# A change to a kernel

A Trainium2 kernel in raw Bass. Each change is traced through the code before it is run; then its result is given, and at the end why.

## The inputs

From the reference program:

~~~python
kernel_name = 'mk_xattn_seq_d4_seqx_r2_28bf42'
~~~

The reference program's inputs, by name, type and shape:

~~~text
x: float32 [4, 1024, 512]
ctx_2048: float32 [4, 64, 1024]
mask_S_fk1: float32 [1024]
mask_S_fk0: float32 [1024]
L0_xattn_wq: float32 [512, 512]
L0_xattn_wk: float32 [1024, 128]
L0_xattn_wv: float32 [1024, 128]
L0_xattn_wo: float32 [512, 512]
L0_xattn_norm_w: float32 [512]
L1_xattn_Wq: float32 [512, 1024]
L1_xattn_Wk: float32 [1024, 1024]
L1_xattn_Wv: float32 [1024, 1024]
L1_xattn_Wo: float32 [1024, 512]
L1_xattn_bo: float32 [512]
L1_xattn_token_indices_A: int32 [2]
L1_xattn_token_indices_B: int32 [2]
L2_xattn_wq: float32 [512, 512]
L2_xattn_wk: float32 [1024, 128]
L2_xattn_wv: float32 [1024, 128]
L2_xattn_wo: float32 [512, 512]
L2_xattn_norm_w: float32 [512]
L3_xattn_Wq: float32 [512, 1024]
L3_xattn_Wk: float32 [1024, 1024]
L3_xattn_Wv: float32 [1024, 1024]
L3_xattn_Wo: float32 [1024, 512]
L3_xattn_bo: float32 [512]
L3_xattn_token_indices_A: int32 [2]
L3_xattn_token_indices_B: int32 [2]
~~~

## The kernel

This version passes the check below. Parts that the changes do not touch are left out, as marked.

~~~python
from contextlib import ExitStack
import numpy as np
import concourse.bass as bass
from concourse import mybir
F32 = mybir.dt.float32
F32R = mybir.dt.float32r
I32 = mybir.dt.int32
ALU = mybir.AluOpType
ACT = mybir.ActivationFunctionType
AX_X = mybir.AxisListType.X
P = 128
BATCH = 4
TOKENS = 1024
D = 512
DC = D // P
KEYS = 64
CTX = 1024
CC = CTX // P
HEADS = 16
KVH = 4
HD_G = D // HEADS
HK = HEADS * KEYS
KC = HK // P
BLK = 512
NBLK = TOKENS // BLK
TT = BLK // P
HALF = 512
HH = HALF // KEYS
STEPS = 8
PAIRS = 2
ITS = PAIRS * BATCH
G_SCALE = float(np.float32(1.0) / np.sqrt(np.float32(HD_G)))
M_SCALE = 0.125
SUPPRESS = 20.0
EPS = 1e-5
AUX = TT * NBLK * KEYS + DC
def bass_cross_attention_stack(nc, xT, ctxT, wkvM, wkvG, wqG, woG, wqM, woM, normw, bo, masks, idx, xs):
    ctx = ExitStack()
    with ctx:
        def sb(name, shape, dt=F32):
            return ctx.enter_context(nc.sbuf_tensor(name, shape, dt))
        def sem(name):
            return ctx.enter_context(nc.semaphore(name))
        sFM = nc.dram_tensor("s_fm", (PAIRS, KC, DC, P, BATCH, P), F32, kind="Internal").ap()
        sFN = nc.dram_tensor("s_fn", (PAIRS, KC, BATCH // 2, 2, P, D), F32, kind="Internal").ap()
        sKG = nc.dram_tensor("s_kg", (PAIRS, BATCH, 2, P, KEYS), F32, kind="Internal").ap()
        sVG = nc.dram_tensor("s_vg", (PAIRS, BATCH, KEYS, P), F32, kind="Internal").ap()
        sAux = nc.dram_tensor("s_aux", (PAIRS, P, AUX), F32, kind="Internal").ap()
        foldM = sb("foldM", [P, 2, DC, HK], F32R)
        foldN = sb("foldN", [P, 2, KC, D], F32R)
        qT = foldM[:, :, :, HALF:HK]
        oT = foldN[:, :, KC - 2:KC, :]
        X = [sb(f"x{b}", [P, DC, BLK]) for b in range(NBLK)]
        xhl = sb("xhl", [P, 2, DC, BLK], F32R)
        xqhl = sb("xqhl", [P, 2, 2, BLK], F32R)
        xsq = sb("xsq", [P, 2, BLK])
        sqsum = sb("sqsum", [P, BLK])
        prob = [sb(f"prob{b}", [P, TT, HK]) for b in range(2)]
        pT = sb("pT", [P, 2, 2, BLK], F32R)
        pF = sb("pF", [P, 2, BLK])
        kG = sb("kG", [P, 2, HK], F32R)
        vG = sb("vG", [P, KC, P])
        wqo = sb("wqo", [P, 2, DC, D], F32R)
        wraw = sb("wraw", [P, DC, D])
        ring = sb("ring", [P, 4, BLK])
        spare = sb("spare", [P, BLK])
        aux = sb("aux", [P, AUX])
        ident = sb("ident", [P, P])
# ... lines 69 to 78 left out
        bias = aux[:, 0:TT * NBLK * KEYS].rearrange("p (t k) -> p t k", k=KEYS)
        bout = aux[:, TT * NBLK * KEYS:AUX]
        def bank(name):
            return ctx.enter_context(nc.psum_tensor(name, [P, 512], F32))
        OB = [bank(f"OB{c}") for c in range(4)]
        TB = bank("TB")
        MX = bank("MX")
        SB = [bank(f"SB{i}") for i in range(2)]
        FB = [OB[2], OB[3], TB, MX]
        names = ("ctx_in cx_hi cx_lo w_hi w_lo made taken g_hi kv_hi f_hi f_lo folded ev_a ev_d "
                 "ld_w ws_scaled ws_hi ws_lo c_in c_norm "
                 "c_made c_f c_eq c_m1 c_m2 c_m3 c_both c_sel c_scale bias_a bias_b aux_st zero idented ld_vg "
                 "ld_kg ld_x0 ld_x1 ld_aux stored0 stored1 scores copied biased maxed evac "
                 "exped hsummed summed normed trans prodd pt_hi pt_lo mixed ot_hi ot_lo outd xnew xb_hi xb_lo_p xb_lo_d "
                 "qchunk qd q_hi q_lo x_hi x_lo x_sq rmsd sq_added powd invd fold_hi fa_lo fb_lo").split()
        S = {n: sem("s_" + n) for n in names}
        w_in = [sem(f"s_w_in{i}") for i in range(4)]
        f_in = [sem(f"s_f_in{i}") for i in range(4)]
        f_st = [sem(f"s_f_st{i}") for i in range(2)]
        wg_in = [sem(f"s_wg_in{i}") for i in range(2)]
        g_st = [sem(f"s_g_st{i}") for i in range(PAIRS)]
        ld_ring = [sem(f"s_ld_ring{i}") for i in range(4)]
        block = ctx.enter_context(nc.Block())
        cx = prob[0][:, 0:2, :].rearrange("p a (b n) -> p (a b) n", n=BATCH * KEYS)
        w32 = [prob[1][:, s, :].rearrange("p (c m) -> p c m", c=CC) for s in range(4)]
        wG = X[0][:, :, :].rearrange("p a n -> p (a n)").rearrange("p (s c m) -> p s c m", s=2, c=CC)
        cxhl = xhl[:, :, :, :].rearrange("p s a (b n) -> p s (a b) n", n=BATCH * KEYS)
        flatN = foldN[:, :, :, :].rearrange("p s c n -> p (s c n)")
        whl = [flatN[:, i * 2048:(i + 1) * 2048].rearrange("p (s c m) -> p s c m", s=2, c=CC) for i in range(4)]
        f32 = [X[1][:, i, :] for i in range(4)]
        fhl = [pT[:, i, :, :] for i in range(2)]
        kv = [foldM[:, :, i, 0:BATCH * KEYS] for i in range(2)]
        stK = [xqhl[:, lp, 0, :].rearrange("p (s n) -> p s n", s=2) for lp in range(PAIRS)]
        stV = [pF[:, lp, 0:2 * P].rearrange("p (h n) -> p h n", h=2) for lp in range(PAIRS)]
        kG4 = kG[:, :, :].rearrange("p s (j n) -> p s j n", j=KVH)
        cst = sqsum[:, 0:64]
        idxi = small[:, 56:64].bitcast(I32)
        GROUP = 3
        MASKED = 2 * PAIRS * KC
        AFTER = 3
        EARLY = MASKED - STEPS
        ALL = PAIRS * GROUP + MASKED
        def g_step(lp, i):
            return i if lp == 0 else GROUP + (AFTER + i + 1) + i
        def m_step(n):
            return GROUP + n + min(max(n - AFTER, 0), GROUP)
        def staged(n):
            if n % 2 == 0:
                return ring if n < 8 else X[0]
            if n < EARLY:
                return prob[0][:, 2:4, :].rearrange("p a (o n) -> p (a o) n", n=BLK)
            return wraw
        def own(n, i, r):
            if n // KC % 2 == 0:
                flat = staged(n)[:, 2 * i:2 * i + 2, :].rearrange("p o (b h k) -> p (o b) h k", b=BATCH, h=2)
                return flat[:, :, r, :], FB[2 * i + r][:, :].rearrange("p (ob k) -> p ob k", k=KEYS)
            return staged(n)[:, 2 * i + r, :], FB[2 * i + r][:, :]
        def t_bank(ph, t):
            return MX if ph in (0, 3) and t % 2 else TB
        def fold_part(i, part):
            if i < 8:
                return foldM[:, part, i % 4, (i // 4) * HALF:(i // 4 + 1) * HALF]
            return foldN[:, part, i - 8, :]
        @block.sync
        def _(sp):
            sp.dma_start(cx, ctxT).then_inc(S["ctx_in"], 16)
            for n in range(2):
                sp.dma_start(wG[:, n], wkvG[0, n]).then_inc(wg_in[n], 16)
            def w_load(n):
                if n >= 4:
                    sp.wait_ge(S["w_lo"], n - 3)
                sp.dma_start(w32[n % 4], wkvM[n]).then_inc(w_in[n % 4], 16)
            def f_load(n):
                if n >= 4:
                    sp.wait_ge(S["f_lo"], n - 3)
                src = (wqM if n // KC % 2 == 0 else woM)[n // (2 * KC), n % KC]
                sp.dma_start(f32[n % 4], src).then_inc(f_in[n % 4], 16)
            def f_store(n):
                lp, t = n // (2 * KC), n % KC
                for i in range(2):
                    sp.wait_ge(S["ev_a"], 2 * n + i + 1)
                    sp.wait_ge(S["ev_d"], 2 * n + i + 1)
                    if n // KC % 2 == 0:
                        dst = sFM[lp, t, 2 * i:2 * i + 2].rearrange("o p b n -> p o (b n)")
                    else:
                        dst = sFN[lp, t, i].rearrange("r p d -> p r d")
                    sp.dma_start(dst, staged(n)[:, 2 * i:2 * i + 2, :]).then_inc(f_st[n % 2], 16)
            def g_store(lp, i):
                sp.wait_ge(S["taken"], g_step(lp, i) + 1)
                if i == 0:
                    for b in range(BATCH):
                        sp.dma_start(sKG[lp, b].rearrange("s p k -> p s k"),
                                     stK[lp][:, :, b * KEYS:(b + 1) * KEYS].bitcast(F32)).then_inc(g_st[lp], 16)
                else:
                    sp.dma_start(sVG[lp, 2 * (i - 1):2 * i].rearrange("b k n -> (b k) n"),
                                 stV[lp][:, i - 1]).then_inc(g_st[lp], 16)
            def kg_load(it):
                for r in range(4):
                    sp.dma_start(kG4[32 * r:32 * r + 32, :, :, KEYS * r:KEYS * (r + 1)].bitcast(F32),
                                 sKG.rearrange("l b s (j d) k -> (l b) d s j k", d=HD_G)[it]).then_inc(S["ld_kg"], 16)
            def vg_load(it):
                for a in range(2):
                    for odd in range(2):
                        col = HD_G * (2 * odd + a)
                        sp.dma_start(vG[64 * a:64 * a + 64, odd::2, col:col + HD_G],
                                     sVG.rearrange("l b k (g d) -> (l b) k g d", d=HD_G)[it]).then_inc(S["ld_vg"], 16)
            for n in range(4):
                w_load(n)
                if n < 2:
# ... lines 188 to 191 left out
            sp.dma_start(cst[:, 0:16], masks).then_inc(S["c_in"], 16)
            sp.dma_start(cst[:, 24:32], bo).then_inc(S["c_in"], 16)
            for n in range(4, MASKED + 9):
                if n < MASKED:
                    w_load(n)
                if n == 5:
                    for i in range(GROUP):
                        g_store(0, i)
                    for i in range(2):
                        sp.dma_start(wG[:, i], wkvG[1, i]).then_inc(wg_in[i], 16)
                    f_load(2)
                    f_load(3)
                if 0 <= n - 12 < GROUP:
                    g_store(1, n - 12)
                if n >= 9:
                    f_store(n - 9)
                if 4 <= n - 3 < MASKED:
                    f_load(n - 3)
                if n == 11:
                    sp.dma_start(wraw[:, :, :], wqG[0]).then_inc(S["ld_w"], 16)
                if n == 19:
                    sp.wait_ge(S["zero"], 2)
                    for i in range(PAIRS):
                        sp.wait_ge(g_st[i], (BATCH + 2) * 16)
                    kg_load(0)
                if n == 21:
                    vg_load(0)
                if n == 20:
                    sp.wait_ge(f_st[0], 4 * 32)
                if 20 <= n < 20 + DC:
                    sp.dma_start(ring[:, n - 20, :], xT[0, 0, :, n - 20, :]).then_inc(ld_ring[n - 20], 16)
                if n == MASKED:
                    for c in range(DC):
                        sp.wait_ge(S["x_lo"], c + 1)
                        sp.wait_ge(S["x_sq"], c + 1)
                        sp.dma_start(ring[:, c, :], xT[0, 1, :, c, :]).then_inc(ld_ring[c], 16)
            sp.wait_ge(f_st[1], 16 * 32)
            sp.wait_ge(S["ws_lo"], DC)
            sp.dma_start(wraw[:, :, :], woG[0]).then_inc(S["ld_w"], 16)
            sp.wait_ge(f_st[0], 16 * 32)
            sp.dma_start(X[0][:, :, :], xT[0, 0]).then_inc(S["ld_x0"], 16)
            def body(it, lp, first, last):
                b = it - BATCH * lp
                nxt = (it + 1) // BATCH
                def x_of(blk):
                    return xs[it, blk] if lp else xT[it, blk]
                def ring_load(slot, src, *waits):
                    for name, count in waits:
                        sp.wait_ge(S[name], count)
                    sp.dma_start(ring[:, slot, :], src).then_inc(ld_ring[slot], 16)
                def half(hf, c):
                    return sFM[lp, 4 * hf:4 * hf + 4, c, :, b, :].rearrange("t p n -> p t n")
                def half_load(hf, c, *waits):
                    for name, count in waits:
                        sp.wait_ge(S[name], count)
                    sp.dma_start(ring[:, c, :].rearrange("p (t n) -> p t n", t=4), half(hf, c)).then_inc(ld_ring[c], 16)
                if not first:
                    sp.wait_ge(S["scores"], 32 * it - 16)
                    kg_load(it)
                    for c in range(DC):
                        ring_load(c, x_of(0)[:, c, :], ("fb_lo", 12 * it + c - 3))
                    vg_load(it)
                    sp.wait_ge(S["ws_lo"], 8 * it + 4)
                    sp.dma_start(wraw[:, :, :], woG[lp]).then_inc(S["ld_w"], 16)
                    for c in range(DC):
                        half_load(0, c, ("x_lo", 8 * it + c + 1), ("x_sq", 8 * it + c + 1))
                    sp.wait_ge(S["stored0"], 16 * it)
                    sp.dma_start(X[0][:, :, :], x_of(0)).then_inc(S["ld_x0"], 16)
                    for c in range(DC):
                        ring_load(c, x_of(1)[:, c, :], ("fa_lo", 4 * it + c + 1))
                else:
                    for c in range(DC):
                        half_load(0, c, ("x_lo", c + 5), ("x_sq", c + 5))
                if first:
                    sp.wait_ge(S["aux_st"], 2 * 16)
                else:
                    sp.wait_ge(S["xnew"], 16 * it)
                sp.dma_start(aux[:, :], sAux[lp]).then_inc(S["ld_aux"], 16)
                if not first:
                    sp.wait_ge(S["stored1"], 16 * it)
                sp.dma_start(X[1][:, :, :], x_of(1)).then_inc(S["ld_x1"], 16)
                for c in range(DC):
                    if first:
                        half_load(1, c, ("fa_lo", c + 1))
                    else:
                        half_load(1, c, ("x_lo", 8 * it + c + 5), ("x_sq", 8 * it + c + 5))
                if not last:
                    sp.wait_ge(S["ws_lo"], 8 * it + 8)
                    sp.dma_start(wraw[:, :, :], wqG[nxt]).then_inc(S["ld_w"], 16)
                for t in range(KC):
                    sp.wait_ge(S["fb_lo"], 12 * it + t + 1)
                    for r in range(2):
                        sp.dma_start(ring[64 * r:64 * r + 64, t % 4, :],
                                     sFN[lp, t, b // 2, r, 64 * (b % 2):64 * (b % 2) + 64, :]).then_inc(ld_ring[t % 4], 16)
            for it in range(ITS):
                body(it, it // BATCH, it == 0, it == ITS - 1)
            sp.wait_ge(S["stored0"], 16 * ITS)
            sp.wait_ge(S["stored1"], 16 * (ITS - 1 + DC))
        @block.tensor
        def _(pe):
            def three(out, a_hi, a_lo, b_hi, b_lo, start, stop):
                pe.matmul(out, a_hi, b_hi, start=start, stop=False)
                pe.matmul(out, a_hi, b_lo, start=False, stop=False)
                return pe.matmul(out, a_lo, b_hi, start=False, stop=stop)
            pe.wait_ge(S["ctx_in"], 16)
            def g_made(lp, i):
                step = g_step(lp, i)
                if step >= 2:
                    pe.wait_ge(S["taken"], step - 1)
                if i < 2:
                    pe.wait_ge(wg_in[i], 16 * (lp + 1))
                for c in range(CC):
                    if i == 0:
                        last = pe.matmul(OB[step % 2][:, 0:BATCH * KEYS], wG[:, 0, c, :], cx[:, c, :],
                                         start=(c == 0), stop=(c == CC - 1))
                    else:
                        last = pe.matmul(OB[step % 2][:, 0:P], cx[:, c, (i - 1) * P:i * P], wG[:, 1, c, :],
                                         start=(c == 0), stop=(c == CC - 1))
                last.then_inc(S["made"], 1)
            def m_made(n):
                step = m_step(n)
                pe.wait_ge(S["taken"], step - 1)
                if n == 0:
                    pe.wait_ge(S["cx_lo"], 2)
                if n == EARLY:
                    pe.wait_ge(S["q_lo"], 4)
                pe.wait_ge(S["w_lo"], n + 1)
                for c in range(CC):
                    last = three(OB[step % 2][:, 0:BATCH * KEYS], whl[n % 4][:, 0, c, :], whl[n % 4][:, 1, c, :],
                                 cxhl[:, 0, c, :], cxhl[:, 1, c, :], c == 0, c == CC - 1)
                last.then_inc(S["made"], 1)
            def folding(n):
                pe.wait_ge(S["taken"], m_step(n) + 1)
                pe.wait_ge(S["f_lo"], n + 1)
                w, x = fhl[n % 2], kv[n % 2]
                parts = ((0, 0), (0, 1), (1, 0))
                for i in range(2):
                    if n > 0:
                        pe.wait_ge(S["ev_a"], 2 * n + i - 1)
                        pe.wait_ge(S["ev_d"], 2 * n + i - 1)
                    for a in range(2 if n // KC % 2 == 0 else 1):
                        for m, (p, q) in enumerate(parts):
                            for r in range(2):
# ... lines 335 to 339 left out
                                else:
                                    last = pe.matmul(FB[2 * i + r][:, :], x[rows, p, i * P:(i + 1) * P], w[rows, q, :],
                                                     start=(m == 0), stop=(m == 2))
                    last.then_inc(S["folded"], 1)
            for i in range(GROUP):
                g_made(0, i)
# ... lines 346 to 353 left out
            def q_bound(it, ph, first):
                k = 4 * it + ph
                a = 2 * it + ph
                for c in range(DC):
# ... lines 358 to 364 left out
                    if ph == 0:
                        pe.wait_ge(S["ws_lo"], 8 * it + c + 1)
                    pe.wait_ge(S["x_lo"], 4 * a + c + 1)
                    for j in range(4):
                        if c == 0 and first:
                            if j == 0:
                                pe.wait_ge(S["taken"], ALL if ph else ALL - STEPS)
                            elif j == 2:
                                pe.wait_ge(S["ev_a"], (2 * MASKED if ph else 2 * EARLY) - 1)
                            elif j == 3:
                                pe.wait_ge(S["ev_d"], (2 * MASKED if ph else 2 * EARLY) - 1)
                        elif c == 0:
                            pe.wait_ge(S["xnew"], 4 * (k - 2) + j + 1)
# ... lines 378 to 391 left out
            def transposes(it, ph, t, first, tail=False):
# ... lines 393 to 395 left out
                if first and ph == 1 and t == 0:
                    pe.wait_ge(S["ev_a"], 2 * MASKED)
                elif ph == 3 and t == 1:
                    pe.wait_ge(S["ot_lo"], 8 * it + 8)
# ... lines 400 to 411 left out
            def open_out(it, ph, c, tail=False):
                k = 4 * it + ph
                if ph < 2 and not tail:
                    pe.wait_ge(S["q_lo"], 4 * (2 * it + ph) + c + 1)
                else:
                    pe.wait_ge(S["xnew"], 4 * (k - 2) + c + 1)
# ... lines 418 to 430 left out
            def mixing(it, ph, j, first):
                k = 4 * it + ph
                pe.wait_ge(S["pt_hi"], 8 * (k - 1) + 2 * j + 2)
                if j == 0:
                    pe.wait_ge(S["ld_vg"], 64 * (it + 1))
                    if first and ph == 1:
                        pe.wait_ge(S["ev_d"], 2 * MASKED)
                if j > 0 or ph == 2:
                    pe.wait_ge(S["ot_lo"], 4 * (2 * it + ph - 1) + j)
# ... lines 440 to 443 left out
            def out_part(it, ph, j, part):
                a = 2 * it + ph - 1
                pe.wait_ge(S["ot_lo"], 4 * a + j + 1)
                if ph == 1 and part == 0:
                    pe.wait_ge(S["ws_lo"], 8 * it + 4 + j + 1)
                for c in (2 * part, 2 * part + 1):
                    if j == 0:
                        open_out(it, ph, c)
                    last = three(OB[c][:, :], wqo[:, 0, j, c * P:(c + 1) * P], wqo[:, 1, j, c * P:(c + 1) * P],
                                 oT[:, 0, j % 2, :], oT[:, 1, j % 2, :], j == 0, j == 3)
                    if j == 3:
                        last.then_inc(S["outd"], 1)
            def scores(it, ph, u, first):
# ... lines 457 to 472 left out
                if ph < 2:
                    a = 2 * it + ph
                    if u == 0:
                        pe.wait_ge(S["ld_kg"], 64 * (it + 1))
                    for i in range(2):
                        j = 2 * hf + i
# ... lines 479 to 494 left out
            def grouped_first(it):
                for u in range(STEPS):
                    scores(it, 0, u, True)
                    m_made(EARLY + u)
                    if u > 0:
                        folding(EARLY + u - 1)
                folding(MASKED - 1)
            def grouped_masked(it, tail=False):
                for u in range(STEPS):
                    if u % 2 == 0 and u > 0:
                        transposes(it, 0, u, False, tail)
                        transposes(it, 0, u + 1, False, tail)
                    if u > 0:
                        product(it, 0, u - 1, False, tail)
                    if not tail:
                        scores(it, 0, u, False)
                product(it, 0, KC - 1, False, tail)
# ... lines 512 to 555 left out
            def body(it, first):
                q_bound(it, 0, first)
                if first:
                    grouped_first(it)
                else:
                    grouped_masked(it)
                q_bound(it, 1, first)
                grouped_grouped(it, first)
                masked_grouped(it, first)
                masked_masked(it, first)
# ... lines 566 to 570 left out
        def _(act):
            def w_hi(n):
                act.wait_ge(w_in[n % 4], 16 * (n // 4 + 1))
                if n >= 4:
                    act.wait_ge(S["made"], m_step(n - 4) + 1)
                act.activation(whl[n % 4][:, 0], w32[n % 4], ACT.Copy).then_inc(S["w_hi"], 1)
            def f_hi(n):
                act.wait_ge(f_in[n % 4], 16 * (n // 4 + 1))
                if n >= 2:
                    act.wait_ge(S["folded"], 2 * (n - 1))
                act.activation(fhl[n % 2][:, 0, :], f32[n % 4], ACT.Copy).then_inc(S["f_hi"], 1)
            def kv_hi(n):
                act.wait_ge(S["made"], m_step(n) + 1)
                if n >= 2:
                    act.wait_ge(S["folded"], 2 * (n - 1))
                act.activation(kv[n % 2][:, 0, :], OB[m_step(n) % 2][:, 0:BATCH * KEYS], ACT.Copy).then_inc(S["kv_hi"], 1)
            def taken_out(n):
                for i in range(2):
                    act.wait_ge(S["folded"], 2 * n + i + 1)
                    if n >= 2 and i == 0:
                        act.wait_ge(f_st[n % 2], 32 * (n // 2))
                    if n == EARLY + 1 and i == 0:
                        act.wait_ge(S["ws_lo"], DC)
                    to, out = own(n, i, 0)
                    act.activation(to, out, ACT.Copy).then_inc(S["ev_a"], 1)
            def x_hi(it, ph, c, first):
                a = 2 * it + ph
                act.wait_ge(ld_ring[c], 16 * (8 * it + (ph + 1 if first else 2 * ph + 1)))
                if not (first and ph == 0 and c < 2):
                    act.wait_ge(S["qchunk"], 4 * a + c - 1)
                act.activation(xqhl[:, 0, c % 2, :], ring[:, c, :], ACT.Copy).then_inc(S["x_hi"], 1)
                if c >= 2:
                    act.wait_ge(S["sq_added"], 3 * a + 1)
                elif not (first and ph == 0):
                    act.wait_ge(S["sq_added"], 3 * a - 1 + c)
                act.activation(xsq[:, c % 2, :], ring[:, c, :], ACT.Square).then_inc(S["x_sq"], 1)
            def ws_hi(it, i):
                c = i % DC
                if i < DC:
                    act.wait_ge(S["ws_scaled"], 4 * it + c + 1)
                else:
                    if c == 0:
                        act.wait_ge(S["ld_w"], 32 * (it + 1))
                    if c < DC - 1:
                        act.wait_ge(S["qchunk"], 4 * (2 * it + 1) + c + 1)
                act.activation(wqo[:, 0, c, :], wraw[:, c, :], ACT.Copy).then_inc(S["ws_hi"], 1)
            def g_hi(lp):
                step = g_step(lp, 0)
                act.wait_ge(S["made"], step + 1)
                act.activation(stK[lp][:, 0], OB[step % 2][:, 0:BATCH * KEYS], ACT.Copy).then_inc(S["g_hi"], 1)
            act.wait_ge(S["ctx_in"], 16)
            for h in range(2):
                act.activation(cxhl[:, 0, 4 * h:4 * h + 4, :], cx[:, 4 * h:4 * h + 4, :], ACT.Copy).then_inc(S["cx_hi"], 1)
            for n in range(2):
                w_hi(n)
            g_hi(0)
            for n in range(2, 4):
                w_hi(n)
            f_hi(0)
            for n in range(EARLY):
                kv_hi(n)
                if n == AFTER:
                    g_hi(1)
                w_hi(n + 4)
                if n > 0:
                    taken_out(n - 1)
                f_hi(n + 1)
                if 12 <= n < 12 + DC:
                    ws_hi(0, n - 12)
                if n == 20:
                    for i in range(PAIRS):
                        act.wait_ge(g_st[i], (BATCH + 2) * 16)
                    act.wait_ge(S["bias_b"], PAIRS)
                    x_hi(0, 0, 0, True)
                    x_hi(0, 0, 1, True)
            taken_out(EARLY - 1)
            def exp(it, ph, u):
                k = 4 * it + ph
                act.wait_ge(S["evac"], 8 * k + u + 1)
                own = prob[ph % 2][:, u % 4, (u // 4) * HALF:(u // 4 + 1) * HALF]
                if ph < 2:
                    if u == 0:
                        act.wait_ge(S["invd"], 2 * it + ph + 1)
                    act.activation(own, own, ACT.Exp, scale=inv[ph][:, u % 4:u % 4 + 1]).then_inc(S["exped"], 1)
                else:
                    act.activation(own, own, ACT.Exp).then_inc(S["exped"], 1)
            def q_hi(a):
                for j in range(4):
                    act.wait_ge(S["qd"], 4 * a + j + 1)
                    act.activation(qT[:, 0, j, :], OB[j][:, :], ACT.Copy).then_inc(S["q_hi"], 1)
            def copied(it, ph, u):
                act.wait_ge(S["scores"], 8 * (4 * it + ph) + u + 1)
                act.activation(prob[ph][:, u % 4, (u // 4) * HALF:(u // 4 + 1) * HALF], SB[u % 2][:, :],
                               ACT.Copy).then_inc(S["copied"], 1)
            def pt_hi(it, ph, t):
                act.wait_ge(S["trans"], 8 * (4 * it + ph - 1) + t + 1)
                if ph in (0, 3) and t in (3, 5, 7):
                    act.wait_ge(S["prodd"], 3 * (2 * it - (ph == 0)) + t // 2)
                to = pT[:, t % 2, 0, :] if ph in (0, 3) else pF[:, t % 2, :]
                act.activation(to, t_bank(ph, t)[:, :], ACT.Copy).then_inc(S["pt_hi"], 1)
            def ot_hi(a, j):
                act.wait_ge(S["mixed"], 4 * a + j + 1)
                act.activation(oT[:, 0, j % 2, :], MX[:, :], ACT.Copy).then_inc(S["ot_hi"], 1)
            def part_hi(it, i, first):
                if i < 4:
                    act.wait_ge(ld_ring[i % 4], 16 * (8 * it + (3 if first else 2)))
                else:
                    act.wait_ge(ld_ring[i % 4], 16 * (8 * it + 2 * (1 + i // 4)))
                act.activation(fold_part(i, 0), ring[:, i % 4, :], ACT.Copy).then_inc(S["fold_hi"], 1)
            def xb_hi(it, ph):
                k = 4 * it + ph
                for c in range(DC):
                    act.wait_ge(S["xnew"], 4 * (k - 1) + c + 1)
                    act.activation(xhl[:, 0, c, :], X[ph - 1][:, c, :], ACT.Copy).then_inc(S["xb_hi"], 1)
            def store(it, blk):
                act.wait_ge(S["xnew"], 16 * it + 4 * (3 + blk))
                act.dma_start(xs[it + BATCH, blk], X[blk][:, :, :]).then_inc(S[f"stored{blk}"], 16)
            def body(it, first, last):
                if not first:
# ... lines 690 to 700 left out
                for u in range(STEPS):
                    if not first and u >= 2:
                        pt_hi(it, 0, u)
                    if not first and u == 1:
                        store(it - 1, 0)
                    if u == 6:
                        x_hi(it, 1, 0, first)
                        x_hi(it, 1, 1, first)
                    if first and u == 0:
                        act.wait_ge(f_st[1], 32 * EARLY // 2)
                    copied(it, 0, u)
                    if u > 0:
                        exp(it, 0, u - 1)
                    if not first and u < 4:
                        part_hi(it, u, first)
                    if first:
                        kv_hi(EARLY + u)
                        if EARLY + u + 4 < MASKED:
                            w_hi(EARLY + u + 4)
                        if u > 0:
                            taken_out(EARLY + u - 1)
                        if EARLY + u + 1 < MASKED:
                            f_hi(EARLY + u + 1)
                exp(it, 0, STEPS - 1)
                if first:
                    taken_out(MASKED - 1)
                x_hi(it, 1, 2, first)
                pt_hi(it, 1, 0)
                ws_hi(it, DC)
                x_hi(it, 1, 3, first)
                pt_hi(it, 1, 1)
                ws_hi(it, DC + 1)
                ot_hi(2 * it, 0)
                pt_hi(it, 1, 2)
                ws_hi(it, DC + 2)
                if not first:
                    store(it - 1, 1)
# ... lines 738 to 793 left out
            for c in range(DC):
                act.wait_ge(S["xnew"], 16 * ITS - 4 + c + 1)
                act.dma_start(xs[ITS - 1 + BATCH, 1, :, c, :], X[1][:, c, :]).then_inc(S["stored1"], 16)
        @block.vector
        def _(dve):
            def lo_part(out, psum, hi):
                return dve.tensor_tensor(out, psum, hi.bitcast(F32), ALU.subtract)
            dve.memset(gscale, G_SCALE).then_inc(S["idented"], 1)
            dve.memset(ones, 1.0).then_inc(S["idented"], 1)
            dve.memset(small[:, 12:16], -0.5).then_inc(S["idented"], 1)
            dve.memset(kG[:, :, :].bitcast(F32), 0.0).then_inc(S["zero"], 1)
            dve.memset(vG[:, :, :], 0.0).then_inc(S["zero"], 1)
            def w_lo(n):
                dve.wait_ge(S["w_hi"], n + 1)
                lo_part(whl[n % 4][:, 1], w32[n % 4], whl[n % 4][:, 0]).then_inc(S["w_lo"], 1)
            def f_lo(n):
                dve.wait_ge(S["f_hi"], n + 1)
                lo_part(fhl[n % 2][:, 1, :], f32[n % 4], fhl[n % 2][:, 0, :]).then_inc(S["f_lo"], 1)
            def g_out(lp, i):
                bank = OB[g_step(lp, i) % 2]
                if i == 0:
                    dve.wait_ge(S["g_hi"], lp + 1)
                    lo_part(stK[lp][:, 1], bank[:, 0:BATCH * KEYS], stK[lp][:, 0]).then_inc(S["taken"], 1)
                else:
                    dve.wait_ge(S["made"], g_step(lp, i) + 1)
                    dve.tensor_copy(stV[lp][:, i - 1], bank[:, 0:P]).then_inc(S["taken"], 1)
            def kv_lo(n):
                dve.wait_ge(S["kv_hi"], n + 1)
                lo_part(kv[n % 2][:, 1, :], OB[m_step(n) % 2][:, 0:BATCH * KEYS], kv[n % 2][:, 0, :]).then_inc(S["taken"], 1)
            def taken_out(n):
                for i in range(2):
                    dve.wait_ge(S["folded"], 2 * n + i + 1)
                    if n >= 2 and i == 0:
                        dve.wait_ge(f_st[n % 2], 32 * (n // 2))
                    if n == EARLY + 1 and i == 0:
                        dve.wait_ge(S["ws_lo"], DC)
                    to, out = own(n, i, 1)
                    dve.tensor_copy(to, out).then_inc(S["ev_d"], 1)
            for h in range(2):
                dve.wait_ge(S["cx_hi"], h + 1)
                lo_part(cxhl[:, 1, 4 * h:4 * h + 4, :], cx[:, 4 * h:4 * h + 4, :], cxhl[:, 0, 4 * h:4 * h + 4, :]
                        ).then_inc(S["cx_lo"], 1)
            for n in range(2):
                w_lo(n)
            for i in range(GROUP):
                g_out(0, i)
            for n in range(2, 4):
                w_lo(n)
            f_lo(0)
            for n in range(EARLY):
                kv_lo(n)
                if 0 <= n - AFTER < GROUP:
                    g_out(1, n - AFTER)
                w_lo(n + 4)
                if n > 0:
                    taken_out(n - 1)
                f_lo(n + 1)
            taken_out(EARLY - 1)
            def pt_lo(it, ph, t):
                dve.wait_ge(S["pt_hi"], 8 * (4 * it + ph - 1) + t + 1)
                lo_part(pT[:, t % 2, 1, :], t_bank(ph, t)[:, :], pT[:, t % 2, 0, :]).then_inc(S["pt_lo"], 1)
            def ot_lo(a, j):
                dve.wait_ge(S["ot_hi"], 4 * a + j + 1)
                lo_part(oT[:, 1, j % 2, :], MX[:, :], oT[:, 0, j % 2, :]).then_inc(S["ot_lo"], 1)
            def part_lo(it, i):
                dve.wait_ge(S["fold_hi"], 16 * it + i + 1)
                lo_part(fold_part(i, 1), ring[:, i % 4, :], fold_part(i, 0)).then_inc(S["fa_lo"], 1)
            def q_lo(it, ph):
                a = 2 * it + ph
                for j in range(4):
                    if j == 3:
                        dve.wait_ge(S["qchunk"], 4 * a + 4)
                        dve.tensor_scalar(inv[ph], SB[1][:, 0:TT], 1.0 / D, EPS, ALU.mult, ALU.add
                                          ).then_inc(S["rmsd"], 1)
                    dve.wait_ge(S["q_hi"], 4 * a + j + 1)
                    lo_part(qT[:, 1, j, :], OB[j][:, :], qT[:, 0, j, :]).then_inc(S["q_lo"], 1)
# ... lines 870 to 891 left out
            def sums(it, ph, u, first):
                k = 4 * it + ph
                dve.wait_ge(S["exped"], 8 * k + u + 1)
                own = prob[ph % 2][:, u % 4, (u // 4) * HALF:(u // 4 + 1) * HALF].rearrange("p (h k) -> p h k", k=KEYS)
                if not (first and ph == 0 and u < 2):
                    dve.wait_ge(S["summed"], 8 * k + u - 1)
                dve.reduce_sum(hsum[u % 2], own, AX_X).then_inc(S["hsummed"], 1)
                dve.wait_ge(S["hsummed"], 8 * k + u + 1)
                if not (first and ph == 0 and u < 2):
                    dve.wait_ge(S["normed"], 8 * k + u - 1)
                dve.reciprocal(rsum[u % 2], hsum[u % 2]).then_inc(S["summed"], 1)
# ... lines 903 to 914 left out
            def xb_lo(it, ph):
                for c in (2, 3):
                    dve.wait_ge(S["xb_hi"], 4 * (2 * it + ph - 1) + c + 1)
                    lo_part(xhl[:, 1, c, :], X[ph - 1][:, c, :], xhl[:, 0, c, :]).then_inc(S["xb_lo_d"], 1)
# ... lines 919 to 993 left out
        def _(pool):
# ... lines 995 to 1001 left out
            def ws_scale(it, c, lp):
                if c == 0:
                    pool.wait_ge(S["ld_w"], 32 * it + 16)
                pool.tensor_tensor(wraw[:, c, :], wraw[:, c, :],
                                   norms[:, 4 * lp + c:4 * lp + c + 1].broadcast_to([P, D]), ALU.mult
                                   ).then_inc(S["ws_scaled"], 1)
            def ws_lo(it, i):
                c = i % DC
                pool.wait_ge(S["ws_hi"], 8 * it + i + 1)
                pool.tensor_tensor(wqo[:, 1, c, :], wraw[:, c, :], wqo[:, 0, c, :].bitcast(F32), ALU.subtract
                                   ).then_inc(S["ws_lo"], 1)
            keys = xsq[:, 0, 0:2 * KEYS].rearrange("p (w k) -> p w k", w=2)
            sel = [xsq[:, 1, i * KEYS:(i + 1) * KEYS] for i in range(8)]
# ... lines 1015 to 1072 left out
            def less_max(it, ph, u):
                own = prob[ph % 2][:, u % 4, (u // 4) * HALF:(u // 4 + 1) * HALF].rearrange("p (h k) -> p h k", k=KEYS)
                pool.wait_ge(S["maxed"], 8 * (4 * it + ph) + u + 1)
                pool.tensor_tensor(own, own, hmax[u % 2].unsqueeze(2).broadcast_to([P, HH, KEYS]), ALU.subtract
                                   ).then_inc(S["evac"], 1)
            def norm(it, ph, u):
                own = prob[ph % 2][:, u % 4, (u // 4) * HALF:(u // 4 + 1) * HALF].rearrange("p (h k) -> p h k", k=KEYS)
                pool.wait_ge(S["summed"], 8 * (4 * it + ph) + u + 1)
                pool.tensor_tensor(own, own, rsum[u % 2].unsqueeze(2).broadcast_to([P, HH, KEYS]), ALU.mult
                                   ).then_inc(S["normed"], 1)
# ... lines 1083 to 1099 left out
            def part_lo(it, i):
                pool.wait_ge(S["fold_hi"], 16 * it + i + 1)
                pool.tensor_tensor(fold_part(i, 1), ring[:, i % 4, :], fold_part(i, 0).bitcast(F32), ALU.subtract
                                   ).then_inc(S["fb_lo"], 1)
            def xb_lo(it, ph):
                for c in (0, 1):
                    pool.wait_ge(S["xb_hi"], 4 * (2 * it + ph - 1) + c + 1)
                    pool.tensor_tensor(xhl[:, 1, c, :], X[ph - 1][:, c, :], xhl[:, 0, c, :].bitcast(F32),
                                       ALU.subtract).then_inc(S["xb_lo_p"], 1)
            def inverse(it, ph):
                a = 2 * it + ph
                pool.wait_ge(S["rmsd"], a + 1)
                pool.tensor_tensor(inv[ph], inv[ph], mhalf, ALU.pow).then_inc(S["powd"], 1)
                pool.wait_ge(S["powd"], a + 2)
                pool.tensor_tensor(inv[ph], inv[ph], gscale, ALU.mult).then_inc(S["invd"], 1)
            def body(it, first, nxt):
                x_lo(it, 0, 0, first)
                x_lo(it, 0, 1, first)
                if not first:
                    norm(it - 1, 3, STEPS - 3)
                x_lo(it, 0, 2, first)
                x_lo(it, 0, 3, first)
                if not first:
                    norm(it - 1, 3, STEPS - 2)
                    norm(it - 1, 3, STEPS - 1)
                inverse(it, 0)
                for u in range(STEPS):
                    if u == STEPS - 1:
                        x_lo(it, 1, 0, first)
                        x_lo(it, 1, 1, first)
                    less_max(it, 0, u)
                    if u > 0:
                        norm(it, 0, u - 1)
                x_lo(it, 1, 2, first)
                norm(it, 0, STEPS - 1)
                x_lo(it, 1, 3, first)
                for i in range(DC - 1):
                    ws_lo(it, DC + i)
                inverse(it, 1)
                for u in range(STEPS):
                    less_max(it, 1, u)
                    if 0 < u < STEPS - 1:
                        norm(it, 1, u - 1)
                    if u == 0:
                        ws_lo(it, 2 * DC - 1)
                xb_lo(it, 1)
                norm(it, 1, STEPS - 2)
                norm(it, 1, STEPS - 1)
                for u in range(STEPS - 2):
                    if u < 2:
                        part_lo(it, 4 + 2 * u)
                        part_lo(it, 5 + 2 * u)
                    else:
                        part_lo(it, 6 + u)
                        if nxt is not None:
                            ws_scale(it + 1, u - 2, nxt)
                    norm(it, 2, u)
                xb_lo(it, 2)
                norm(it, 2, STEPS - 2)
                norm(it, 2, STEPS - 1)
                for u in range(STEPS - 2):
                    if u < 4:
                        part_lo(it, 12 + u)
                    if u >= 2 and nxt is not None:
                        ws_lo(it + 1, u - 2)
                    if u < STEPS - 3:
                        norm(it, 3, u)
# ... lines 1167 to 1171 left out
def _chunked(w):
    return w.reshape(-1, P, w.shape[1]).transpose(1, 0, 2)
def kernel(**inputs):
# ... lines 1175 to 1197 left out
    for name, a in data.items():
        a = _np.ascontiguousarray(a)
        arrays[f"in_{name}_dram"] = a
        args.append(nc.dram_tensor(f"in_{name}_dram", a.shape, _mybir.dt.from_np(a.dtype), kind="ExternalInput").ap())
    shape = (ITS + BATCH, NBLK, P, DC, BLK)
    args.append(nc.dram_tensor("out_0_dram", shape, _mybir.dt.float32, kind="ExternalOutput").ap())
# ... lines 1204 to 1208 left out
~~~

## The check

Each version is built for the chip and then run in the instruction-level simulator with its race detector on. The run must end, and the outputs must be finite and agree with the reference within bounds. A version can fail by a data race, a semaphore race, a deadlock, NaN or inf, wrong values, a read of memory that it has not written, or a refusal by the build. The simulator fills memory that was never written with NaN and refuses most reads of bytes that still belong to an earlier tile. The race detector takes semaphore waits and drains, with what follows from them, as order. Queue order serves between TensorE's matmuls and transposes, except in the row-tile case below; on another engine it does not order a compute instruction's write after an earlier compute instruction's read, whatever the distance. It also counts as data races, when nothing orders them, two engines on one PSUM bank and 32-partition quadrant, reads included; two matmuls from different row tiles of one tiling mode into one bank and quadrant; and two Pool instructions in which different Q7 cores both read or both write the same 16 partitions, the cores being counted from each operand's start partition. A wait on an engine's compute instruction covers its earlier compute instructions. Most reads of SBUF or PSUM bytes last written under another tensor's name are refused, padding included.

## Change 1, to the kernel above

~~~diff
--- before.py
+++ after.py
@@ -43,7 +43,7 @@
             return ctx.enter_context(nc.semaphore(name))
         sFM = nc.dram_tensor("s_fm", (PAIRS, KC, DC, P, BATCH, P), F32, kind="Internal").ap()
         sFN = nc.dram_tensor("s_fn", (PAIRS, KC, BATCH // 2, 2, P, D), F32, kind="Internal").ap()
-        sKG = nc.dram_tensor("s_kg", (PAIRS, BATCH, 2, P, KEYS), F32, kind="Internal").ap()
+        sKG = nc.dram_tensor("s_kg", (PAIRS, P, 2, BATCH, KEYS), F32, kind="Internal").ap()
         sVG = nc.dram_tensor("s_vg", (PAIRS, BATCH, KEYS, P), F32, kind="Internal").ap()
         sAux = nc.dram_tensor("s_aux", (PAIRS, P, AUX), F32, kind="Internal").ap()
         foldM = sb("foldM", [P, 2, DC, HK], F32R)
@@ -94,7 +94,7 @@
         S = {n: sem("s_" + n) for n in names}
         w_in = [sem(f"s_w_in{i}") for i in range(4)]
         f_in = [sem(f"s_f_in{i}") for i in range(4)]
-        f_st = [sem(f"s_f_st{i}") for i in range(2)]
+        f_st = [sem(f"s_f_st{i}") for i in range(6)]
         wg_in = [sem(f"s_wg_in{i}") for i in range(2)]
         g_st = [sem(f"s_g_st{i}") for i in range(PAIRS)]
         ld_ring = [sem(f"s_ld_ring{i}") for i in range(4)]
@@ -122,12 +122,17 @@
             return i if lp == 0 else GROUP + (AFTER + i + 1) + i
         def m_step(n):
             return GROUP + n + min(max(n - AFTER, 0), GROUP)
+        lower = prob[0][:, 0:2, :].rearrange("p a (o n) -> p (a o) n", n=BLK)
+        upper = prob[0][:, 2:4, :].rearrange("p a (o n) -> p (a o) n", n=BLK)
+        STAGES = (ring, lower, upper, X[0], wraw, X[1])
+        HOME = ((0, 2, 4, 0, 2, 4, 0, 2) + (3, 1, 0, 2) * 2 + (3, 1, 2) * 2 + (3, 1)
+                + (4, 3, 4, 3, 4, 3, 5, 3))
         def staged(n):
-            if n % 2 == 0:
-                return ring if n < 8 else X[0]
-            if n < EARLY:
-                return prob[0][:, 2:4, :].rearrange("p a (o n) -> p (a o) n", n=BLK)
-            return wraw
+            return STAGES[HOME[n]]
+        def uses(n):
+            return HOME[:n].count(HOME[n])
+        def stores(home):
+            return HOME.count(home)
         def own(n, i, r):
             if n // KC % 2 == 0:
                 flat = staged(n)[:, 2 * i:2 * i + 2, :].rearrange("p o (b h k) -> p (o b) h k", b=BATCH, h=2)
@@ -135,15 +140,20 @@
             return staged(n)[:, 2 * i + r, :], FB[2 * i + r][:, :]
         def t_bank(ph, t):
             return MX if ph in (0, 3) and t % 2 else TB
+        def kg_part(it, r):
+            src = sKG[it // BATCH].rearrange("(j d) s b k -> b d s j k", d=HD_G)[it % BATCH]
+            return kG4[32 * r:32 * r + 32, :, :, KEYS * r:KEYS * (r + 1)].bitcast(F32), src
         def fold_part(i, part):
             if i < 8:
                 return foldM[:, part, i % 4, (i // 4) * HALF:(i // 4 + 1) * HALF]
             return foldN[:, part, i - 8, :]
         @block.sync
         def _(sp):
-            sp.dma_start(cx, ctxT).then_inc(S["ctx_in"], 16)
-            for n in range(2):
-                sp.dma_start(wG[:, n], wkvG[0, n]).then_inc(wg_in[n], 16)
+            for h in range(2):
+                sp.dma_start(cx[:, 4 * h:4 * h + 4], ctxT[:, 4 * h:4 * h + 4]).then_inc(S["ctx_in"], 16)
+                sp.dma_start(wG[:, 0, 4 * h:4 * h + 4], wkvG[0, 0, :, 4 * h:4 * h + 4]).then_inc(wg_in[0], 16)
+            for h in range(2):
+                sp.dma_start(wG[:, 1, 4 * h:4 * h + 4], wkvG[0, 1, :, 4 * h:4 * h + 4]).then_inc(wg_in[1], 16)
             def w_load(n):
                 if n >= 4:
                     sp.wait_ge(S["w_lo"], n - 3)
@@ -162,20 +172,17 @@
                         dst = sFM[lp, t, 2 * i:2 * i + 2].rearrange("o p b n -> p o (b n)")
                     else:
                         dst = sFN[lp, t, i].rearrange("r p d -> p r d")
-                    sp.dma_start(dst, staged(n)[:, 2 * i:2 * i + 2, :]).then_inc(f_st[n % 2], 16)
+                    sp.dma_start(dst, staged(n)[:, 2 * i:2 * i + 2, :]).then_inc(f_st[HOME[n]], 16)
             def g_store(lp, i):
                 sp.wait_ge(S["taken"], g_step(lp, i) + 1)
                 if i == 0:
-                    for b in range(BATCH):
-                        sp.dma_start(sKG[lp, b].rearrange("s p k -> p s k"),
-                                     stK[lp][:, :, b * KEYS:(b + 1) * KEYS].bitcast(F32)).then_inc(g_st[lp], 16)
+                    sp.dma_start(sKG[lp].rearrange("p s b k -> p s (b k)"), stK[lp].bitcast(F32)).then_inc(g_st[lp], 16)
                 else:
                     sp.dma_start(sVG[lp, 2 * (i - 1):2 * i].rearrange("b k n -> (b k) n"),
                                  stV[lp][:, i - 1]).then_inc(g_st[lp], 16)
             def kg_load(it):
                 for r in range(4):
-                    sp.dma_start(kG4[32 * r:32 * r + 32, :, :, KEYS * r:KEYS * (r + 1)].bitcast(F32),
-                                 sKG.rearrange("l b s (j d) k -> (l b) d s j k", d=HD_G)[it]).then_inc(S["ld_kg"], 16)
+                    sp.dma_start(*kg_part(it, r)).then_inc(S["ld_kg"], 16)
             def vg_load(it):
                 for a in range(2):
                     for odd in range(2):
@@ -198,26 +205,28 @@
                     for i in range(GROUP):
                         g_store(0, i)
                     for i in range(2):
-                        sp.dma_start(wG[:, i], wkvG[1, i]).then_inc(wg_in[i], 16)
+                        for h in range(2):
+                            sp.dma_start(wG[:, i, 4 * h:4 * h + 4], wkvG[1, i, :, 4 * h:4 * h + 4]).then_inc(wg_in[i], 16)
                     f_load(2)
                     f_load(3)
                 if 0 <= n - 12 < GROUP:
                     g_store(1, n - 12)
                 if n >= 9:
                     f_store(n - 9)
+                if n - 9 == MASKED - 3:
+                    sp.wait_ge(f_st[4], 32 * stores(4))
+                    sp.wait_ge(S["ws_lo"], DC)
+                    sp.dma_start(wraw[:, :, :], woG[0]).then_inc(S["ld_w"], 16)
+                    sp.wait_ge(S["zero"], 2)
+                    sp.wait_ge(g_st[0], 3 * 16)
+                    vg_load(0)
                 if 4 <= n - 3 < MASKED:
                     f_load(n - 3)
-                if n == 11:
+                if n == 14:
+                    sp.wait_ge(f_st[4], 32 * 2)
                     sp.dma_start(wraw[:, :, :], wqG[0]).then_inc(S["ld_w"], 16)
-                if n == 19:
-                    sp.wait_ge(S["zero"], 2)
-                    for i in range(PAIRS):
-                        sp.wait_ge(g_st[i], (BATCH + 2) * 16)
-                    kg_load(0)
-                if n == 21:
-                    vg_load(0)
                 if n == 20:
-                    sp.wait_ge(f_st[0], 4 * 32)
+                    sp.wait_ge(f_st[0], 32 * stores(0))
                 if 20 <= n < 20 + DC:
                     sp.dma_start(ring[:, n - 20, :], xT[0, 0, :, n - 20, :]).then_inc(ld_ring[n - 20], 16)
                 if n == MASKED:
@@ -225,10 +234,7 @@
                         sp.wait_ge(S["x_lo"], c + 1)
                         sp.wait_ge(S["x_sq"], c + 1)
                         sp.dma_start(ring[:, c, :], xT[0, 1, :, c, :]).then_inc(ld_ring[c], 16)
-            sp.wait_ge(f_st[1], 16 * 32)
-            sp.wait_ge(S["ws_lo"], DC)
-            sp.dma_start(wraw[:, :, :], woG[0]).then_inc(S["ld_w"], 16)
-            sp.wait_ge(f_st[0], 16 * 32)
+            sp.wait_ge(f_st[3], 32 * stores(3))
             sp.dma_start(X[0][:, :, :], xT[0, 0]).then_inc(S["ld_x0"], 16)
             def body(it, lp, first, last):
                 b = it - BATCH * lp
@@ -267,7 +273,9 @@
                 else:
                     sp.wait_ge(S["xnew"], 16 * it)
                 sp.dma_start(aux[:, :], sAux[lp]).then_inc(S["ld_aux"], 16)
-                if not first:
+                if first:
+                    sp.wait_ge(f_st[5], 32 * stores(5))
+                else:
                     sp.wait_ge(S["stored1"], 16 * it)
                 sp.dma_start(X[1][:, :, :], x_of(1)).then_inc(S["ld_x1"], 16)
                 for c in range(DC):
@@ -298,9 +306,11 @@
                 step = g_step(lp, i)
                 if step >= 2:
                     pe.wait_ge(S["taken"], step - 1)
-                if i < 2:
-                    pe.wait_ge(wg_in[i], 16 * (lp + 1))
                 for c in range(CC):
+                    if i < 2 and c % 4 == 0:
+                        pe.wait_ge(wg_in[i], 32 * lp + 16 + 4 * c)
+                    if lp == 0 and i == 0 and c == 4:
+                        pe.wait_ge(S["ctx_in"], 32)
                     if i == 0:
                         last = pe.matmul(OB[step % 2][:, 0:BATCH * KEYS], wG[:, 0, c, :], cx[:, c, :],
                                          start=(c == 0), stop=(c == CC - 1))
@@ -587,10 +597,12 @@
             def taken_out(n):
                 for i in range(2):
                     act.wait_ge(S["folded"], 2 * n + i + 1)
-                    if n >= 2 and i == 0:
-                        act.wait_ge(f_st[n % 2], 32 * (n // 2))
-                    if n == EARLY + 1 and i == 0:
+                    if uses(n) and i == 0:
+                        act.wait_ge(f_st[HOME[n]], 32 * uses(n))
+                    if n == EARLY and i == 0:
                         act.wait_ge(S["ws_lo"], DC)
+                    if HOME[n] == 5 and i == 0:
+                        act.wait_ge(S["f_lo"], MASKED)
                     to, out = own(n, i, 0)
                     act.activation(to, out, ACT.Copy).then_inc(S["ev_a"], 1)
             def x_hi(it, ph, c, first):
@@ -618,8 +630,8 @@
                 step = g_step(lp, 0)
                 act.wait_ge(S["made"], step + 1)
                 act.activation(stK[lp][:, 0], OB[step % 2][:, 0:BATCH * KEYS], ACT.Copy).then_inc(S["g_hi"], 1)
-            act.wait_ge(S["ctx_in"], 16)
             for h in range(2):
+                act.wait_ge(S["ctx_in"], 16 * (h + 1))
                 act.activation(cxhl[:, 0, 4 * h:4 * h + 4, :], cx[:, 4 * h:4 * h + 4, :], ACT.Copy).then_inc(S["cx_hi"], 1)
             for n in range(2):
                 w_hi(n)
@@ -635,11 +647,16 @@
                 if n > 0:
                     taken_out(n - 1)
                 f_hi(n + 1)
-                if 12 <= n < 12 + DC:
-                    ws_hi(0, n - 12)
+                if 15 <= n < 15 + DC:
+                    ws_hi(0, n - 15)
+                if 12 <= n < 16:
+                    if n == 12:
+                        act.wait_ge(S["zero"], 2)
+                        act.wait_ge(g_st[0], 3 * 16)
+                    act.dma_start(*kg_part(0, n - 12)).then_inc(S["ld_kg"], 16)
                 if n == 20:
                     for i in range(PAIRS):
-                        act.wait_ge(g_st[i], (BATCH + 2) * 16)
+                        act.wait_ge(g_st[i], 3 * 16)
                     act.wait_ge(S["bias_b"], PAIRS)
                     x_hi(0, 0, 0, True)
                     x_hi(0, 0, 1, True)
@@ -707,7 +724,8 @@
                         x_hi(it, 1, 0, first)
                         x_hi(it, 1, 1, first)
                     if first and u == 0:
-                        act.wait_ge(f_st[1], 32 * EARLY // 2)
+                        act.wait_ge(f_st[1], 32 * stores(1))
+                        act.wait_ge(f_st[2], 32 * stores(2))
                     copied(it, 0, u)
                     if u > 0:
                         exp(it, 0, u - 1)
@@ -823,9 +841,9 @@
             def taken_out(n):
                 for i in range(2):
                     dve.wait_ge(S["folded"], 2 * n + i + 1)
-                    if n >= 2 and i == 0:
-                        dve.wait_ge(f_st[n % 2], 32 * (n // 2))
-                    if n == EARLY + 1 and i == 0:
+                    if uses(n) and i == 0:
+                        dve.wait_ge(f_st[HOME[n]], 32 * uses(n))
+                    if n == EARLY and i == 0:
                         dve.wait_ge(S["ws_lo"], DC)
                     to, out = own(n, i, 1)
                     dve.tensor_copy(to, out).then_inc(S["ev_d"], 1)
~~~

### Trace

1. The diff, hunk by hunk.
- `sKG` becomes `(PAIRS, P, 2, BATCH, KEYS)`, and `f_st` grows to 6 semaphores.
- `staged` goes through `STAGES[HOME[n]]`: ring, lower, upper, X[0], wraw, X[1]. `uses` and `stores` count homes, and `kg_part` builds the kG load.
- The ctx load splits into two DMAs, both on `ctx_in`. The wG loads split into two DMAs each, on `wg_in[i]`.
- `f_store` increments `f_st[HOME[n]]`. `g_store` sends K in one DMA.
- In the SP loop, woG and `vg_load(0)` move to n-9 == 29 and wqG to n == 14. `kg_load(0)` leaves, and the n == 20 wait becomes `stores(0)`.
- The X[0] load waits for `f_st[3]`, and the first X[1] load for `f_st[5]`.
- PE waits for wG and ctx by halves.
- ACT gets new staging waits, ctx waits by half, `ws_hi` from n = 15, and the four kG DMAs at n = 12..15.
- DVE gets the new staging waits.

2. `HOME` written out, with `MASKED` = 32 and `EARLY` = 24:
- n = 0..7: 0,2,4,0,2,4,0,2
- n = 8..15: 3,1,0,2,3,1,0,2
- n = 16..23: 3,1,2,3,1,2,3,1
- n = 24..31: 4,3,4,3,4,3,5,3

The length is 32. Home 0 holds n = 0, 3, 6, 10, 14, so `stores(0)` = 5. The other counts are 5 for home 1, 7 for home 2, 9 for home 3, 5 for home 4 (2, 5, 24, 26, 28) and 1 for home 5 (30). They sum to 32.

3. Is the new `sKG` layout read as it is written? The store is `sKG[lp].rearrange("p s b k -> p s (b k)")` from `stK[lp]`, which is [P, 2, 256]. The load is `(j d) s b k -> b d s j k` with d = 32, so partition 32j+d lands on row d, column j, as the old form did. Each g_st now receives one K and two V increments, 48 in all, and every wait says `3 * 16`. This closes.

4. Is kG written before its zero fill? ACT waits for `zero` 2 and `g_st[0]` 48 before the first part at n = 12. The four parts total 64, which matches `ld_kg` 64*(it+1). The SP loads of later iterations wait for scores first.

5. Do the ctx halves keep their completion order? SP issues `cx[:, 4 * h:4 * h + 4]` for h = 0 and 1, each with `.then_inc(S["ctx_in"], 16)`, and nothing waits between them. ACT runs `act.wait_ge(S["ctx_in"], 16 * (h + 1))`, which is 16 for h = 0, and then reads cx chunks 0..3. PE starts with `pe.wait_ge(S["ctx_in"], 16)` and reads `cx[:, 0, :]`.

6. The semaphore can rise to 32. The Trainium skill's page on DMA says that a DMA's 16 is made up of increments from engines that finish independently. It adds that with two DMAs in flight on one semaphore, a wait for the first's total can pass on the second's early completions. It also says that completion is not FIFO per issuing engine. Ten increments of half 0 and six of half 1 therefore meet the wait at 16 while part of chunks 0..3 is outstanding. Before the change a single DMA made that 16, so the wait was exact. Nothing printed closes this.

7. The same question for wG. `wg_in[0]` gets two DMAs, with only a ctx DMA between them and no wait. PE waits `32 * lp + 16 + 4 * c`: for lp = 0 that is 16 at c = 0 and 32 at c = 4. The 16 can be met by a mixture here too. `wg_in[1]` has the same shape, and for lp = 1 the 48 repeats it. The waits at 32 and 64 are full totals and exact.

8. Are the staging waits exact? ACT and DVE wait `f_st[HOME[n]]` for `32 * uses(n)` before n is written, and `f_store(n)` needs ev_a and ev_d of n. The next pair on a home is therefore issued only after the earlier total was waited for. For n = 3 the wait is 32, for n = 14 it is 128, and for n = 31 on home 3 it is 256. These close.

9. Are the new homes free at first use? X[0] (wG) is first staged at n = 8. The last grouped step is 11, while `m_step(8)` = 14, and folded 17 comes after it on PE. Lower (cx) is first used at n = 9, later still. wraw at n = 2 and 5 is followed by `sp.wait_ge(f_st[4], 64)` before wqG; f_store(5) belongs to that same n = 14, so the wait can be met. At n = 24, ws_lo 4 guards it.

10. X[1] at n = 30 overlays f32. ACT waits `f_lo` 32, which covers both engines' reads. DVE has no such wait before its own writes; f_lo(31) precedes taken_out(30), and the DVE body between them is left out. The `sums` helper holds a self-wait on `hsummed`, but its place there is not visible. This stays open and carries no weight.

11. SP at n == 20: `sp.wait_ge(f_st[0], 32 * stores(0))` asks for 160. `f_store(n - 9)` has by then issued n = 0..11, of which 0, 3, 6 and 10 are home 0: 4*32 = 128. `f_store(14)` belongs to n = 23, on the same queue behind this wait. No other printed line increments `f_st[0]`; the old exact totals of 16*32 leave no room for hidden increments. SP stops there for ever. The old constant 4*32 covered n = 0, 2, 4, 6, all stored by n = 15. This is a certain hang.

12. The later SP waits: at n = 38, `f_st[4]` 160 needs n = 28, stored at n = 37, so it could be met. `f_st[3]` 288 and `f_st[5]` 32 come after the loop, when all are issued. Only the n = 20 wait is unreachable.

13. Weighing. Two independent faults stand. The hang at n == 20 holds on every schedule but needs the run to get well into the fold loop. The partial waits on `ctx_in` and `wg_in` are the first waits of ACT and PE, and both DMAs' increments can meet them with no order between the two. A detector that takes only semaphore waits and drains as order meets that at the start, before the hang. The forecast is a semaphore race on `ctx_in`, with the SP deadlock as the strong second should the detector accept those halves.

Verdict before the run: it fails with a semaphore race (chance of passing: 2 in 100).

### Result

The version failed with a semaphore race.

~~~text
SemaphoreRace: Activation (I-11155) waits for semaphore $100 s_ctx_in >= 16, which can be met by SP (I-52) (incremented it to 16) and also by SP (I-54) (incremented it to 32): on hardware the wait may pass after either.
~~~

## Trying a fix

Steps 5 to 7 found the race: `s_ctx_in >= 16` on Activation can be met by SP's I-52 or I-54, the two ctx halves; `wg_in` has the same shape. Each half needs its own semaphore. Step 11's wait for 160 with 128 issued must follow `f_store(14)`, hence n == 24.

~~~diff
--- before.py
+++ after.py
@@ -86,5 +86,5 @@
         SB = [bank(f"SB{i}") for i in range(2)]
         FB = [OB[2], OB[3], TB, MX]
-        names = ("ctx_in cx_hi cx_lo w_hi w_lo made taken g_hi kv_hi f_hi f_lo folded ev_a ev_d "
+        names = ("cx_hi cx_lo w_hi w_lo made taken g_hi kv_hi f_hi f_lo folded ev_a ev_d "
                  "ld_w ws_scaled ws_hi ws_lo c_in c_norm "
                  "c_made c_f c_eq c_m1 c_m2 c_m3 c_both c_sel c_scale bias_a bias_b aux_st zero idented ld_vg "
@@ -96,5 +96,6 @@
         f_in = [sem(f"s_f_in{i}") for i in range(4)]
         f_st = [sem(f"s_f_st{i}") for i in range(6)]
-        wg_in = [sem(f"s_wg_in{i}") for i in range(2)]
+        ctx_in = [sem(f"s_ctx_in{h}") for h in range(2)]
+        wg_in = [sem(f"s_wg_in{i}") for i in range(4)]
         g_st = [sem(f"s_g_st{i}") for i in range(PAIRS)]
         ld_ring = [sem(f"s_ld_ring{i}") for i in range(4)]
@@ -151,8 +152,8 @@
         def _(sp):
             for h in range(2):
-                sp.dma_start(cx[:, 4 * h:4 * h + 4], ctxT[:, 4 * h:4 * h + 4]).then_inc(S["ctx_in"], 16)
-                sp.dma_start(wG[:, 0, 4 * h:4 * h + 4], wkvG[0, 0, :, 4 * h:4 * h + 4]).then_inc(wg_in[0], 16)
+                sp.dma_start(cx[:, 4 * h:4 * h + 4], ctxT[:, 4 * h:4 * h + 4]).then_inc(ctx_in[h], 16)
+                sp.dma_start(wG[:, 0, 4 * h:4 * h + 4], wkvG[0, 0, :, 4 * h:4 * h + 4]).then_inc(wg_in[h], 16)
             for h in range(2):
-                sp.dma_start(wG[:, 1, 4 * h:4 * h + 4], wkvG[0, 1, :, 4 * h:4 * h + 4]).then_inc(wg_in[1], 16)
+                sp.dma_start(wG[:, 1, 4 * h:4 * h + 4], wkvG[0, 1, :, 4 * h:4 * h + 4]).then_inc(wg_in[2 + h], 16)
             def w_load(n):
                 if n >= 4:
@@ -207,5 +208,5 @@
                     for i in range(2):
                         for h in range(2):
-                            sp.dma_start(wG[:, i, 4 * h:4 * h + 4], wkvG[1, i, :, 4 * h:4 * h + 4]).then_inc(wg_in[i], 16)
+                            sp.dma_start(wG[:, i, 4 * h:4 * h + 4], wkvG[1, i, :, 4 * h:4 * h + 4]).then_inc(wg_in[2 * i + h], 16)
                     f_load(2)
                     f_load(3)
@@ -226,8 +227,8 @@
                     sp.wait_ge(f_st[4], 32 * 2)
                     sp.dma_start(wraw[:, :, :], wqG[0]).then_inc(S["ld_w"], 16)
-                if n == 20:
+                if n == 24:
                     sp.wait_ge(f_st[0], 32 * stores(0))
-                if 20 <= n < 20 + DC:
-                    sp.dma_start(ring[:, n - 20, :], xT[0, 0, :, n - 20, :]).then_inc(ld_ring[n - 20], 16)
+                if 24 <= n < 24 + DC:
+                    sp.dma_start(ring[:, n - 24, :], xT[0, 0, :, n - 24, :]).then_inc(ld_ring[n - 24], 16)
                 if n == MASKED:
                     for c in range(DC):
@@ -302,5 +303,5 @@
                 pe.matmul(out, a_hi, b_lo, start=False, stop=False)
                 return pe.matmul(out, a_lo, b_hi, start=False, stop=stop)
-            pe.wait_ge(S["ctx_in"], 16)
+            pe.wait_ge(ctx_in[0], 16)
             def g_made(lp, i):
                 step = g_step(lp, i)
@@ -309,7 +310,7 @@
                 for c in range(CC):
                     if i < 2 and c % 4 == 0:
-                        pe.wait_ge(wg_in[i], 32 * lp + 16 + 4 * c)
+                        pe.wait_ge(wg_in[2 * i + c // 4], 16 * (lp + 1))
                     if lp == 0 and i == 0 and c == 4:
-                        pe.wait_ge(S["ctx_in"], 32)
+                        pe.wait_ge(ctx_in[1], 16)
                     if i == 0:
                         last = pe.matmul(OB[step % 2][:, 0:BATCH * KEYS], wG[:, 0, c, :], cx[:, c, :],
@@ -632,5 +633,5 @@
                 act.activation(stK[lp][:, 0], OB[step % 2][:, 0:BATCH * KEYS], ACT.Copy).then_inc(S["g_hi"], 1)
             for h in range(2):
-                act.wait_ge(S["ctx_in"], 16 * (h + 1))
+                act.wait_ge(ctx_in[h], 16)
                 act.activation(cxhl[:, 0, 4 * h:4 * h + 4, :], cx[:, 4 * h:4 * h + 4, :], ACT.Copy).then_inc(S["cx_hi"], 1)
             for n in range(2):
~~~

Each half's first wait now counts one DMA; the second wG load follows `taken` 3, hence PE's earlier waits. At SP's n == 24 all five ring stores are issued. ACT's n == 20 needs ring chunks 0 and 1, sent by SP's n == 25, which needs ACT and DVE only through n = 17, so no cycle is visible. Left-out lines remain a risk, as does step 10's open question on DVE writing `X[1]` after its own read. Chance of passing: 83 in 100.

The patched version passed the check.

The run confirms that the patched program ends without a race in the simulator; it was not run on a chip. It cures both faults. No run tested the separate semaphores or the move to `n == 24` alone. The first ring loads of `xT` now go out four SP iterations later, which gives up some of their lead over ACT. The move need not have gone as far as `n == 24`: `f_store(14)` is issued at SP's n = 23, ahead of this wait in the loop body, so by the count `n == 23` would have served. Another place to mend was `HOME`, by staging n = 14 elsewhere than in `ring`. No run tested `n == 23`.

## Why change 1 failed

The rule is in the message; the Trainium skill's page on DMA gives the reason: engines finish independently, so two DMAs in flight on one semaphore can fill a count between them. In the earlier passing kernel one DMA made each 16. By that page a chip would be exposed too: the wait may pass while part of cx chunks 0 to 3 has not landed, so ACT or PE can read stale bytes.

The hang at `n == 20` has another rule: a queue cannot wait for an increment that only a later instruction of its own issues. The old literal `4 * 32` counted stores already issued.

The trace in hindsight. Steps 5 and 6 decided it. Step 7's doubt on `wg_in` rests on the same rule, though the message names only `ctx_in`. Recounting bears out step 11's hang: `f_store(14)` comes at SP's n = 23. No run showed it, since the race was reported first. At `n == 24` in the patched version all 160 can be reached. Step 10 rested on the left-out DVE body; the patched version keeps those lines, adds no wait there, and passes.

To carry over. When one DMA is split into pieces on the same semaphore, check every wait for less than the full total: with both pieces in flight it does not show that the first has landed. When a literal count becomes a computed total, check that each counted store is issued before the wait on the same queue.
